# A change to a kernel

A Trainium2 kernel in Tile. Each change is traced through the code before it is run; then its result is given, and at the end why.

## The inputs

From the reference program:

~~~python
kernel_name = 'mk_gnn_ffn_d1_gnn_r8_071fa7'
~~~

The reference program's inputs, by name, type and shape:

~~~text
x: float32 [6250, 256]
src: int32 [100000]
dst: int32 [100000]
edge_attr_96: float32 [100000, 96]
L0_gnn_u: float32 [8, 64]
L0_gnn_W1: float32 [608, 1024]
L0_gnn_b1: float32 [1024]
L0_gnn_W2: float32 [1024, 256]
L0_gnn_b2: float32 [256]
L0_ffn_gate_w: float32 [256, 16]
L0_ffn_gate_b: float32 [16]
L0_ffn_w1: float32 [16, 256, 512]
L0_ffn_b1: float32 [16, 512]
L0_ffn_w2: float32 [16, 512, 256]
L0_ffn_b2: float32 [16, 256]
L0_ffn_gamma: float32 [256]
L0_ffn_beta: float32 [256]
~~~

## The kernel

This version passes the check below. Parts that the changes do not touch are left out, as marked.

~~~python
from contextlib import ExitStack
import concourse.bass as bass
import concourse.tile as tile
from concourse import mybir
from concourse.bass import IndirectOffsetOnAxis, ds
from concourse.masks import make_identity
from concourse._compat import with_exitstack
F32 = mybir.dt.float32
BF16 = mybir.dt.bfloat16
I32 = mybir.dt.int32
U32 = mybir.dt.uint32
AF = mybir.ActivationFunctionType
# ... lines 13 to 16 left out
P = 125
PA = 80
RR = 8
GW = 2
# ... lines 21 to 24 left out
JS = 3
# ... lines 26 to 31 left out
SLOTS = 12
# ... lines 33 to 55 left out
):
    nc = tc.nc
    N, D = x.shape
    E, EF = edge.shape
# ... lines 60 to 64 left out
    EP = P * RR
# ... lines 66 to 81 left out
    assert N == NT * P and E == EJ * P and ER % (E // 100) == 0 and sum(BT) == NT and GW + sum(GR) == NG and sum(IB) == NG
# ... lines 83 to 85 left out
    assert WE % (2 * WB) == 0 and WB * EF <= 512 and N0 == 2 and GW == 2 and WE <= RR * JS and P * GRP[GW - 1][0] <= EP * JR[0] <= ER // 2 and all(i == 1 for i in IB[:GW])
# ... lines 87 to 117 left out
    before = const.tile([128, 128], F32, name="before")
# ... lines 119 to 144 left out
    keep = [di_p.tile([P, RR, j], F32, name="keep%d" % c) for c, j in enumerate(JR)]
    bar = [di_p.tile([P, RR, j], F32, name="bar%d" % c) for c, j in enumerate(JR)]
    kall = di_p.tile([P, len(JR), RR], F32, name="kall")
    rawp = edges.enter_context(tc.tile_pool(name="raw", bufs=2, side="right"))
    chunks = []
    for c, j in enumerate(JR):
        k = -(-j // JS)
        cut = [j * i // k for i in range(k + 1)]
        chunks += [(c, cut[i], cut[i + 1] - cut[i]) for i in reversed(range(k))]
    raws = {}
    def load_edges(i):
        c, s, n = chunks[i]
        e0, J = REG[c]
        raw = rawp.tile([P, RR, JS, EF], F32, name="raw")
        src = edge[e0:e0 + EP * J].rearrange("(p r j) f -> p r j f", p=P, j=J)
        for o, i_ in halves(raw[:, :, :n], src[:, :, s:s + n]):
            nc.sync.dma_start(o.rearrange("p r j f -> p r (j f)"), i_.rearrange("p r j f -> p r (j f)"))
        raws[i] = raw
    rwp = edges.enter_context(tc.tile_pool(name="rw", bufs=2, side="right"))
    ix = edges.enter_context(tc.tile_pool(name="ix", bufs=1, side="right"))
# ... lines 165 to 175 left out
    pTp = banks.enter_context(tc.tile_pool(name="pT", bufs=1, space=PSUM))
# ... lines 177 to 183 left out
    early = rwp.tile([P, RR, JS, 2 * EF], F32, name="rw").rearrange("p r j f -> p (r j f)")
# ... lines 185 to 189 left out
    dis = [ix.tile([P, RR * J + 1], I32, name="di%d" % c) for c, (e0, J) in enumerate(REG)]
# ... lines 191 to 196 left out
    def load_ids(c):
        e0, J = REG[c]
        L, di = RR * J, dis[c]
# ... lines 200 to 204 left out
    def mark_runs(c):
        J = JR[c]
        L, di = RR * J, dis[c]
# ... lines 208 to 212 left out
    def limits():
        nc.vector.tensor_scalar(low, part_i[:100], float(ER // L100), float(P * GRP[GW - 1][0]), op0=OP.is_equal, op1=OP.mult)
        nc.vector.memset(limit, 2.0 * N)
        at_p = ix.tile([100, 1], F32, name="at_p")
        for c in range(len(JR) - 1):
            lo, q = P * GRP[GW + sum(GR[:c + 1]) - 1][0], REG[c][0] // L100 - 1
# ... lines 219 to 221 left out
    def check_order():
        L = L100
        nc.vector.tensor_tensor(viol[:, 0, :], ids100[:, 0:L], ids100[:, 1:L + 1], op=OP.is_gt)
        nc.vector.tensor_tensor(viol[:, 1, :], ids100[:, 0:L], ids100[:, WE:L + WE], op=OP.is_equal)
        nc.vector.scalar_tensor_tensor(viol[:, 1, :], ids100[:, 0:L], float(P * GRP[GW - 1][0]), viol[:, 1, :],
                                       op0=OP.is_ge, op1=OP.mult)
    def check_fit():
        L = L100
        red = ix.tile([100, 3], F32, name="red")
        nc.vector.tensor_reduce(red[:, 0:1], viol.rearrange("p h k -> p (h k)"), AX.X, OP.max)
        nc.vector.tensor_tensor(red[:, 1:2], ids100[:, L - 1:L], limit, op=OP.is_ge)
        nc.vector.tensor_tensor(red[:, 2:3], ids100[:, 0:1], low, op=OP.is_lt)
        ps_v = eps.tile([P, 3], F32, name="ps")
        nc.tensor.matmul(ps_v, ones[:100, :P], red, start=True, stop=True)
        bad = ix.tile([P, 1], F32, name="bad")
        nc.vector.tensor_reduce(bad, ps_v, AX.X, OP.add)
        nc.vector.tensor_scalar(misfit, bad[0:1, :], 1.0, None, op0=OP.min)
        nc.vector.tensor_scalar(shift, bad[0:1, :], 1.0, float(EP * JR[0]), op0=OP.min, op1=OP.mult)
        nc.vector.tensor_scalar(nf, bad, 0.0, None, op0=OP.is_equal)
# ... lines 241 to 250 left out
    def steps():
        for i, (c, s, n) in enumerate(chunks):
# ... lines 253 to 256 left out
            raw, prev = raws.pop(i), prevs.pop(c, None)
            rw = rwp.tile([P, RR, JS, 2 * EF], F32, name="rw")
            bcast = [P, RR, EF]
            for j in reversed(range(n)):
                x_j, su, mx = raw[:, :, j, :], rw[:, :, j, 0:EF], rw[:, :, j, EF:]
# ... lines 262 to 291 left out
        parts, of = [], 0
# ... lines 293 to 298 left out
        for cost, whole, end in steps():
# ... lines 300 to 313 left out
    def chain_runs(c):
        prev = prevs.pop(c)
        ct = chp.tile([P, RR, 2 * EF], F32, name="ct")
        kb, kp, kb2 = (chp.tile([P, RR], F32, name=nm) for nm in ("kbar", "kp", "kbar2"))
        def over_runs():
# ... lines 319 to 323 left out
            run = tuple(a[:, RR - 1, :] for a in prev)
            for h in range(2):
                nc.scalar.copy(ct[:, RR - 1, h * EF:(h + 1) * EF], run[h])
            for r in reversed(range(RR - 1)):
# ... lines 328 to 361 left out
        def to_runs():
            tmp = chp.tile([P, RR, EF], F32, name="tmp")
            for h, k, o0, o1 in ((0, kp, OP.mult, OP.add), (1, kb2, OP.min, OP.max)):
                cs = ct[:, :, h * EF:(h + 1) * EF]
                nc.vector.tensor_tensor(tmp, over_runs.pc[:, None, h * EF:(h + 1) * EF].to_broadcast([P, RR, EF]),
                                        k[:, :, None].to_broadcast([P, RR, EF]), op=o0)
# ... lines 368 to 397 left out
        nc.vector.tensor_scalar(before, row_i, part_i, None, op0=OP.is_gt)
# ... lines 399 to 401 left out
    def node_cols(b):
        g0 = sum(IB[:b])
        return GRP[g0 + IB[b] - 1][0], GRP[g0][1]
    def find_block(t):
        junk = ix.tile([P, NBK], BF16, name="junk")
        nc.scalar.activation(junk, b1r, AF.Sign, scale=-1.0, bias=nhalf[:, t:t + 1], accum_out=acc1[:, t:t + 1])
    def take_blocks(a, z):
# ... lines 409 to 412 left out
        for t in reversed(range(a, z)):
# ... lines 414 to 417 left out
    def find_edge(t):
        junk = ix.tile([P, NBK], BF16, name="junk")
        nc.scalar.activation(junk[:, :KB], gbs_.pop(t), AF.Sign, scale=-1.0, bias=nhalf[:, t:t + 1],
                             accum_out=acc2[:, t:t + 1])
    ends = {}
    def bounds(b):
        a, z = node_cols(b)
        n = z - a
        cols = slice(a, z)
        nc.vector.tensor_scalar(rp[:, cols], acc2[:, cols], float(KB), 0.5, op0=OP.add, op1=OP.mult)
        nc.vector.scalar_tensor_tensor(rp[:, cols], blk_f[:, cols], float(KB), rp[:, cols], op0=OP.mult, op1=OP.add)
        ends[b] = ps_e = pGp.tile([P, GS * NE], F32, name="pg")
        nc.tensor.matmul(ps_e[:, :n], sh, rp[:, cols], start=True, stop=False)
        nc.tensor.matmul(ps_e[:, :n], wrap, rp[:, a + 1:z + 1], start=False, stop=True)
    def counts(b):
        a, z = node_cols(b)
        cols = slice(a, z)
        cnt = ix.tile([P, GS * max(IB)], F32, name="cnt")[:, 0:z - a]
        nc.vector.tensor_sub(cnt, ends[b], rp[:, cols])
        nc.vector.scalar_tensor_tensor(cnt, cnt, nf, cnt_f[:, cols], op0=OP.mult, op1=OP.add)
        nc.vector.tensor_scalar(ne_n[:, cols], cnt, 1.0, None, op0=OP.min)
        nc.vector.tensor_scalar(rc_n[:, cols], cnt, 1.0, None, op0=OP.max)
        nc.vector.reciprocal(rc_n[:, cols], rc_n[:, cols])
        if b < GW:
            nc.vector.tensor_scalar(nw[:, a - W0:z - W0], ne_n[:, cols], nf, None, op0=OP.mult)
    W0 = GRP[GW - 1][0]
# ... lines 444 to 447 left out
    def index_windows(g):
        a, z = GRP[g]
        n = z - a
        def tmp(name):
            return ix.tile([P, GS * max(IB)], F32, name=name)[:, 0:n]
        end, at_f, thr = tmp("end"), tmp("f"), tmp("m")
        nc.vector.tensor_copy(end, ends[g][:, :n])
        ends[g] = end
        nc.vector.tensor_scalar(at_f, end, float(-WE), 0.0, op0=OP.add, op1=OP.max)
        nc.vector.tensor_scalar(win_i[:, a - W0:z - W0], at_f, float(EF), None, op0=OP.mult)
        nc.vector.tensor_sub(thr, rp[:, a:z], at_f)
        G[g]["mk"] = mk = ix.tile([P, GS, 2, WE], F32, name="mk", bufs=2)
        nc.vector.tensor_tensor(mk[:, :n, 0], row_i[:P, None, 0:WE].to_broadcast([P, n, WE]),
                                thr[:, :, None].to_broadcast([P, n, WE]), op=OP.is_ge)
        nc.vector.tensor_scalar(mk[:, :n, 1], mk[:, :n, 0], 2.0, -1.0, op0=OP.mult, op1=OP.add)
        nc.vector.tensor_scalar(mk[:, :n, 1], mk[:, :n, 1], BIG, None, op0=OP.mult)
        G[g]["at"] = ld.tile([P, GS, 128 * (KC - DC + 1)], F32, name="at")
    def take_window(g, i, w):
        j = GRP[g][0] - W0 + i
        nc.gpsimd.indirect_dma_start(out=w.rearrange("p k f -> p (k f)"), out_offset=None, in_=flat,
                                     in_offset=IndirectOffsetOnAxis(ap=win_i[:, j:j + 1], axis=0))
        G[g].setdefault("win", []).append(w)
# ... lines 470 to 495 left out
        nc.vector.tensor_reduce(G[g]["at"][:, i, 0:EF], G[g]["pw"][i].rearrange("p (k f) -> p f k", f=EF), AX.X, OP.add)
# ... lines 497 to 509 left out
    def mean_window(g, i):
        t = GRP[g][0] + i
        mean(G[g]["at"][:, i, :], rc_n[:, t:t + 1])
    def index_nodes(b):
        a, z = node_cols(b)
# ... lines 515 to 519 left out
        end = tmp("end")
# ... lines 521 to 559 left out
    def stats_x(g, half):
        a, z = GRP[g]
        n, xt = z - a, G[g]["xt"]
        if half == 0:
            G[g]["mv"] = sm.tile([P, GS, 2], F32, name="mva")
        for i in range(n)[half * 2:half * 2 + 2]:
            bs = sm.tile([P, 6], F32, name="bsa")
            nc.vector.bn_stats(bs, xt[:, i, :])
            nc.vector.bn_aggr(G[g]["mv"][:, i, :], bs)
    def root_x(g):
        n = GRP[g][1] - GRP[g][0]
        G[g]["rs"] = rs = sm.tile([P, GS], F32, name="rsa")
        nc.scalar.activation(rs[:, :n], G[g]["mv"][:, :n, 1], AF.Sqrt, bias=eps_t)
    def scale_x(g):
        n = GRP[g][1] - GRP[g][0]
        rs, mv = G[g]["rs"], G[g]["mv"]
        G[g]["nb"], G[g]["rs1"] = nb, rs1 = sm.tile([P, GS], F32, name="nba"), sm.tile([P, GS], F32, name="rs1")
        nc.vector.reciprocal(rs[:, :n], rs[:, :n])
        nc.vector.scalar_tensor_tensor(nb[:, :n], mv[:, :n, 0], -1.0, rs[:, :n], op0=OP.mult, op1=OP.mult)
        nc.vector.tensor_scalar(rs1[:, :n], rs[:, :n], 1.0, None, op0=OP.add)
    def norm_x(g):
        n = GRP[g][1] - GRP[g][0]
        G[g]["xn"] = xn = wk.tile([P, GS, D], F32, name="xn", bufs=1)
        for i in range(n):
            nc.scalar.activation(xn[:, i, :], G[g]["xt"][:, i, :], AF.Identity, scale=G[g]["rs"][:, i:i + 1],
                                 bias=G[g]["nb"][:, i:i + 1])
# ... lines 586 to 595 left out
            G[g]["at"] = ld.tile([P, GS, 128 * (KC - DC + 1)], F32, name="at")
# ... lines 597 to 619 left out
        pT = pTp.tile([128, GS * P], F32, name="pT")
# ... lines 621 to 676 left out
        pT = pTp.tile([128, GS * P], F32, name="pT")
# ... lines 678 to 750 left out
        for nm, bufs in (("tb", 1), ("wp", 3), ("xg", 4), ("bk", 3)):
# ... lines 752 to 862 left out
        pX = pTp.tile([128, DC, 2, 128], F32, name="pT")
# ... lines 864 to 871 left out
            nc.vector.tensor_copy(to_i, xb[:, :, D + 1])
        else:
            far = MB["xg"].tile([128, 2], F32, name="far")
            nc.vector.tensor_scalar(far, MB["half"], MB["seen"][:, b - NA:b - NA + 1], float(2 * N), op0=OP.is_lt, op1=OP.mult)
            nc.vector.tensor_tensor(to_i, xb[:, :, D + 1], far, op=OP.add)
    def run_block(b, end):
        xT, wt, xb = (BL[b][nm] for nm in ("xT", "wt", "xb"))
        hb = MB["bk"].tile([128, FC, SB], F32, name="hb")
        pB = [acc().rearrange("p (h r) -> p h r", h=2) for _ in range(FC // 2)]
        for half in range(2):
            for i in range(FC // 2):
                m = 2 * i + half
                for k in range(DC):
                    nc.tensor.matmul(pB[i][:, half, :], wt[:, k * FF + m * 128:k * FF + (m + 1) * 128], xT[:, k, :],
                                     start=(k == 0), stop=(k == DC - 1))
                bias = wt[:, B1O + m:B1O + m + 1]
                if half:
                    nc.vector.tensor_scalar(hb[:, m, :], pB[i][:, 1, :], bias, 0.0, op0=OP.add, op1=OP.max)
                else:
                    nc.scalar.activation(hb[:, m, :], pB[i][:, 0, :], AF.Relu, bias=bias)
            if half == 0 and b + 1 < end:
                turn_block(b + 1)
        pY = acc().rearrange("p (h d) -> p h d", h=2)
        order = [2 * i + half for half in range(2) for i in range(FC // 2)]
        for h in range(2):
            for m in order:
                nc.tensor.matmul(pY[:, h, :], hb[:, m, h * 128:(h + 1) * 128], wt[:, W2O + m * D:W2O + (m + 1) * D],
                                 start=(m == order[0]), stop=(m == order[-1]))
        yb = MB["bk"].tile([128, 2, D], F32, name="yb")
        nc.vector.tensor_tensor(yb, pY, xb[:, :, 0:D], op=OP.add)
        for h in range(2):
            nc.scalar.activation(yb[:, h, :], yb[:, h, :], AF.Copy, scale=xb[:, h, D:D + 1])
            d = nc.gpsimd.indirect_dma_start(out=y_d[:, :],
                                             out_offset=IndirectOffsetOnAxis(ap=BL[b]["to"][:, h:h + 1], axis=0),
                                             in_=yb[:, h, :], in_offset=None, bounds_check=2 * N - 1, oob_is_err=False)
            tc.declare_no_dep(d.ins, group="back", reason="each row has a place of its own")
            tc.add_to_no_dep_group("back", d.ins)
            nc.gpsimd.memset(gap, 0.0)
        if b + 3 < end:
            load_block(b + 3)
    tasks = []
    def at_slot(T, fn, *a, cost=0.0):
        tasks.append((T, len(tasks), fn, a, cost))
    stream = edge_stream()
    cuts = []
    def edges_until(c):
        while not stored[c]:
            tell_pe(True)
            next(stream, None)
    def run_edges(us):
        while us > 0:
            tell_pe(True)
            us -= next(stream) or 0.0
    region = [None] * GW + [c for c, k in enumerate(GR) for _ in range(k)]
    for g, (a, z) in enumerate(GRP):
        B, n = SLOTS * g, z - a
        for m in range(HC):
            at_slot(B + m, hidden, g, m)
        for i in range(n):
            at_slot(B + HC + i, output, g, i)
    for g, (a, z) in enumerate(GRP):
        B, n = SLOTS * g, z - a
        if g:
            if g > 1:
                at_slot(max(0, B - 20), take_x, g)
                at_slot(B - 14, stats_x, g, 0, cost=1.2)
                at_slot(B - 13, stats_x, g, 1, cost=1.2)
            if g > 1:
                at_slot(B - 11, root_x, g)
                at_slot(B - 10, scale_x, g, cost=0.5)
            at_slot(B - 9, norm_x, g)
            for i in range(n):
                if g >= GW:
                    late = 3 if g == GW else 0
                    at_slot(B - 10 + late + i // 2, take_edges, region[g], g, i)
                    at_slot(B - 9 + late + i // 2, take_carry, region[g], g, i)
                else:
                    for h in range(2):
                        at_slot(2 * i + h, cut_window, g, i, h * WE // 2, (h + 1) * WE // 2, None)
                        at_slot(2 * i + 1 + h, sum_half, g, i, h)
# ... lines 952 to 958 stand in the diff
            for i in range(n if g >= GW else 0):
                at_slot(B - (4 if g == GW else 6) + i // 2, join_edges, g, i, cost=0.6)
                at_slot(B - (4 if g == GW else 5) + i // 2, mask_edges, g, i)
            for k in range(DC, KC + 1):
                at_slot(B - 3 + k - DC + (1 if g == GW and k < DC + 2 else 0), turn, g, k)
        for i in range(n):
            at_slot(B + HC + 1 + i, residual, g, i, cost=1.1)
        early = GS - n
        at_slot(B + SLOTS + 1 - early, root_b, g)
        at_slot(B + SLOTS + 2 - early, scale_b, g, cost=0.3)
        at_slot(B + SLOTS + 3, norm_b, g)
        for k in range(DC):
            at_slot(B + SLOTS + 4 + k, turn_b, g, k)
        at_slot(B + SLOTS + 6, logits, g)
        at_slot(B + SLOTS + 7, choose, g, cost=2.2)
        at_slot(B + SLOTS + 8, rank, g, cost=1.3)
        at_slot(B + SLOTS + 9, rank_2, g)
        at_slot(B + SLOTS + 10, place, g, cost=1.5)
        for i in range(n):
            at_slot(B + SLOTS + 11 + i // 2, send, g, i)
    T = SLOTS * (NG - 3) + 21
    at_slot(T, open_experts)
    at_slot(T, count_full)
    at_slot(T + 1, table_full)
    at_slot(T + 3, table_full_2)
    for b in range(3):
        at_slot(T + 4 + b, load_block, b)
    T = SLOTS * (NG - 1) + HC + GRP[-1][1] - GRP[-1][0]
    at_slot(T, turn_block, 0)
    for b in range(NA):
        at_slot(T + 1.6 * b, run_block, b, NB)
    at_slot(T + 13, count_all)
    at_slot(T + 14, table_rest)
    at_slot(T + 15, table_rest_2)
    at_slot(T + 16, open_x1)
    assert 1.6 * (NA - 3) > 16
    for b in range(GW, len(IB)):
        a, z = node_cols(b)
        U = max(0, SLOTS * (sum(IB[:b]) - 1) - 10 - (z - a))
        for i, t in enumerate(reversed(range(a, z))):
            if b > GW:
                at_slot(U + i, find_block, t)
            at_slot(U + i + GS + 3, find_edge, t)
        for t0 in range(z - GS, a - GS, -GS):
            t1 = t0 + GS
            at_slot(U + z - t1 + GS, take_blocks, max(t0, a), t1, cost=0.5)
        T = max(0, SLOTS * sum(IB[:b]) - (13 if b == GW else 12))
        at_slot(T, bounds, b, cost=0.4)
        at_slot(T + 1, index_nodes, b, cost=4.0)
        at_slot(T + 1, counts, b, cost=1.0)
    def fill_rows():
        nc.vector.memset(fill[:, D + 1:], float(2 * N))
        for h in range(SB // 128):
            nc.gpsimd.dma_start(xg_d.rearrange("(e n) d -> n e d", n=N)[h * 128:(h + 1) * 128],
                                fill[:, None, :].to_broadcast([128, NE, DR]))
    at_slot(4, fill_rows)
    def loads_1():
        take_x(0)
        nc.sync.dma_start(w1x, w1[0:KC * 128].rearrange("(k p) h -> p k h", p=128))
        for q in range(4):
            nc.sync.dma_start(w1r[q * KR:(q + 1) * KR],
                              w1[KC * 128:KC * 128 + KR].rearrange("k (j m n) -> k m j n", m=4, n=128)[:, q])
        take_x(1)
        load_ids(0)
    def loads_2():
        nc.gpsimd.dma_start(w1u, w1[D + 3 * EF:D + 3 * EF + GF])
        nc.gpsimd.dma_start(u0, u[0:1].rearrange("a g -> g a"))
        nc.gpsimd.dma_start(b1c, b1.rearrange("(k p) -> p k", p=128))
    def loads_3():
        nc.sync.dma_start(b2b, bass.AP(tensor=b2.tensor, offset=b2.offset, ap=[[0, P], [1, D]]))
        nc.sync.dma_start(gws, gate_w.rearrange("(k p) e -> p k e", p=128))
        nc.sync.dma_start(gbs, bass.AP(tensor=gate_b.tensor, offset=gate_b.offset, ap=[[0, P], [1, NE]]))
    def global_part():
        ps_u = eps.tile([128, HC], F32, name="ps")
        for m in range(HC):
            nc.tensor.matmul(ps_u[:, m:m + 1], w1u[:, m * 128:(m + 1) * 128], u0, start=True, stop=True)
        nc.vector.tensor_add(c1, ps_u, b1c)
    def windows_of(t, n):
        t = t.rearrange("p r j f -> p (r j f)")
        return [t[:, h * WE * EF:(h + 1) * WE * EF].rearrange("p (k f) -> p k f", f=EF) for h in range(n)]
    a, z = GRP[0]
    a1, z1 = GRP[1]
    base.append(chp.tile([P, RR, 2 * EF], F32, name="ct").rearrange("p r f -> p (r f)")[:, 0:(NT - W0) * 2 * EF]
                .rearrange("p (t f) -> p t f", f=2 * EF))
    w1u = wk.tile([P, GS, D], F32, name="xn", bufs=1).rearrange("p i d -> p (i d)")[:GF, 0:HID]
    cut_x = windows_of(xrp.tile([P, GS, 2, DR], F32, name="xr"), 1)[0]
    cut_w = w2s[:P].rearrange("p k d -> p (k d)")[:, 0:WE * EF].rearrange("p (k f) -> p k f", f=EF)
    with tc.manual_schedule():
        load_all_ids()
        loads_1()
        nc.gpsimd.memset(base[0], 0.0)
        loads_2()
        more_constants()
        limits()
# ... lines 1053 to 1084 stand in the diff
        space = chp.tile([P, RR, EF], F32, name="tmp").rearrange("p r f -> p (r f)")
        et, ob = space[:, 0:EF + 1], space[:, P:P + 2 * (EF + 1)].rearrange("p (h f) -> p h f", h=2)
        far, df = space[0:1, P:2 * P], space[0:1, 3 * P:4 * P]
        dt_ = space[0:1, 4 * P:5 * P].bitcast(I32)
        dst_v = dst.rearrange("(a b) -> a b", b=P)
        for lo in range(0, N, NC):
            sums = [wk.tile([128, KC + 1, GS * P], F32, name="inT").rearrange("p k n -> p (k n)")[:EF + 1] for _ in range(2)]
            nc.vector.memset(sums[0], 0.0)
            nc.vector.memset(sums[1], -BIG)
            with tc.For_i(0, EJ, 1) as i:
                nc.vector.memset(et[:, EF:], 1.0)
                nc.sync.dma_start(et[:, 0:EF], edge[ds(i * P, P), :])
                nc.sync.dma_start(dt_, dst_v[ds(i, 1), :])
                pt = pTp.tile([128, GS * P], F32, name="pT")[:EF + 1, :P]
                nc.tensor.transpose(pt, et, ident[:P, :P])
                nc.vector.tensor_scalar(df, dt_, float(-lo), None, op0=OP.add)
                nc.vector.tensor_scalar(far, df, 0.0, float(2 * N), op0=OP.is_lt, op1=OP.mult)
                nc.vector.tensor_add(df, df, far)
                nc.vector.tensor_scalar(dt_, df, float(NC), None, op0=OP.min)
                with tc.For_i(0, P, 5) as j0:
                    for j in range(5):
                        v = nc.vector.value_load(dt_[0:1, ds(j0 + j, 1)], min_val=0, max_val=NC)
                        for h, op in ((0, OP.add), (1, OP.max)):
                            nc.vector.tensor_tensor(sums[h][:, ds(v, 1)], sums[h][:, ds(v, 1)], pt[:, ds(j0 + j, 1)], op=op)
            for n0 in range(0, min(NC, N - lo), P):
                n = min(P, NC - n0, N - lo - n0)
                po = acc(P)[:, 0:D]
                for h in range(2):
                    nc.tensor.transpose(po[:n, h * (EF + 1):(h + 1) * (EF + 1)], sums[h][:, n0:n0 + n],
                                        ident[:EF + 1, :EF + 1])
                nc.scalar.copy(ob[:n].rearrange("p h f -> p (h f)"), po[:n, 0:2 * (EF + 1)])
                nc.sync.dma_start(rows_d[lo + n0:lo + n0 + n, :].rearrange("p (h f) -> p h f", h=2), ob[:n, :, 0:EF])
                for t in range((lo + n0) // P, (lo + n0 + n - 1) // P + 1):
                    q0, q1 = max(lo + n0, t * P), min(lo + n0 + n, (t + 1) * P)
                    nc.sync.dma_start(cnt_f[q0 - t * P:q1 - t * P, t:t + 1], ob[q0 - lo - n0:q1 - lo - n0, 0, EF:])
        nc.sync.dma_start(base[0], rows_d[W0 * P:NT * P].rearrange("(i p) f -> p i f", p=P))
        nc.vector.tensor_scalar(nw, cnt_f[:, W0:], 1.0, None, op0=OP.min)
# ... lines 1122 to 1135 stand in the diff
            cut = (cut_w, cut_x)[i]
            cut_window_2(0, i, WE // 2, WE, cut)
            cut_window(0, i, 0, WE // 2, cut)
            for half in range(2):
                sum_window(0, i, cut, half)
        for i in range(z - a):
            max_window(0, i)
            add_window(0, i)
            mask_window(0, i)
            mean_window(0, i)
        counts(1)
        nc.sync.dma_start(w2s, w2.rearrange("(k p) d -> p k d", p=128))
        for k in range(DC, KC + 1):
            turn(0, k)
        cuts += [cut_x]
        for i in range(2):
            load_edges(i)
        for c in range(1, len(JR)):
            load_ids(c)
        keep_x(0)
        tasks.sort(key=lambda t: t[:2])
        T, credit = 0, SLOT
        clock[0] = 0
        for slot, _, fn, args, cost in tasks:
            while slot > T:
                tell_pe()
                while credit > 0 and T >= SLOTS * (GW - 1) - 3:
                    cost_e = next(stream, None)
                    if cost_e is None:
                        break
                    credit -= cost_e
                g = min(T // SLOTS, NG - 1)
                T, credit = T + 1, min(credit, 0.0) + SLOT * (GRP[g][1] - GRP[g][0]) / GS
                clock[0] = T
            if fn is take_edges:
                edges_until(args[0])
            fn(*args)
            credit -= cost
        for b in range(NA, NS):
            run_block(b, NS)
            if b % 4 == 0 and b // 4 - NA // 4 - 1 <= len(BATCH) // 2:
                load_x1()
    with tc.If(nc.values_load(MB["more"][0:1, 0:1]) != 0):
        with tc.manual_schedule():
            for b in range(NS, min(NB, NS + 3)):
                load_block(b)
            turn_block(NS)
            for b in range(NS, NB):
                run_block(b, NB)
    MB["pools"].close()
    banks.close()
    X1, gmb, btb = MB["X1"], MB["gmb"], MB["btb"]
    with tc.tile_pool(name="yl", bufs=5) as yl, tc.tile_pool(name="ft", bufs=3) as ft, \
            tc.tile_pool(name="py", bufs=8, space=PSUM) as py, \
            tc.tile_pool(name="fm", bufs=max(BT) + 2) as fm, tc.manual_schedule():
        ys, outs, sums = {}, {}, {}
        def load_y(k):
            n = BT[k]
            ys[k] = [yl.tile([P, max(BT), D], F32, name="yk%d" % c)[:, 0:n] for c in range(2)]
            for c in range(2):
                for o, i in halves(ys[k][c], of_batch(y_d[c * N:(c + 1) * N, :], k)):
                    nc.sync.dma_start(o, i)
        def add_y(k):
            ps = []
            for i in range(BT[k]):
                if i % 2 == 0:
                    bank = py.tile([P, 2, D], F32, name="py")
                ps.append(bank[:, i % 2, :])
                for c in range(2):
                    nc.tensor.matmul(ps[i], ident[:P, :P], ys[k][c][:, i, :], start=(c == 0), stop=(c == 1))
            ys.pop(k)
            sums[k] = ps
        def stats_y(k):
            n, ps = BT[k], sums[k]
            mv = fm.tile([P, max(BT), 2], F32, name="mvc")[:, 0:n]
            rs, nb = (fm.tile([P, max(BT)], F32, name=nm)[:, 0:n] for nm in ("rsc", "nbc"))
            for i in range(n):
                bs = fm.tile([P, 6], F32, name="bsc")
                nc.vector.bn_stats(bs, ps[i])
                nc.vector.bn_aggr(mv[:, i, :], bs)
# ... lines 1216 to 1274 left out
~~~

## The check

Each version is built for the chip and then run in the instruction-level simulator with its race detector on. The run must end, and the outputs must be finite and agree with the reference within bounds. A version can fail by a data race, a semaphore race, a deadlock, NaN or inf, wrong values, a read of memory that it has not written, or a refusal by the build. The simulator fills memory that was never written with NaN and refuses most reads of bytes that still belong to an earlier tile. Tile gives a tile its slot at its first write; tiles of one tag take their slots in the order in which the code first writes them, while other ready work may be reordered; a deadlock over slots is found when the kernel is built.

## Change 1, to the kernel above

~~~diff
--- before.py
+++ after.py
@@ -952,7 +952,7 @@
                     at_slot(2 * i + 1, max_window, g, i, cost=4.7)
                     at_slot(2 * i + 2, add_window, g, i, cost=0.9)
                     at_slot(2 * i + 2, mask_window, g, i, cost=0.4)
-                    at_slot(2 * i + 3, mean_window, g, i)
+                    at_slot(min(2 * i + 5, SLOTS - 2), mean_window, g, i)
             at_slot(B - 7, keep_x, g)
             for k in range(DC):
                 at_slot(B - 6 + k, turn, g, k)
@@ -1053,32 +1053,14 @@
         nc.scalar.copy(gap, eps_t[0:1])
         nc.vector.memset(fill, 0.0)
         block_starts()
+        check_order()
         for t in reversed(range(a, z)):
             find_block(t)
         take_blocks(a, z)
         for t in reversed(range(a1, z1)):
             find_block(t)
+        check_fit()
         take_blocks(a1, z1)
-        check_order()
-        check_fit()
-        global_part()
-        stats_x(0, 0)
-        for t in reversed(range(*node_cols(GW))):
-            find_block(t)
-        for t in reversed(range(a, z)):
-            find_edge(t)
-        bounds(0)
-        index_windows(0)
-        for i in range(z - a):
-            take_window(0, i, windows_of(rawp.tile([P, RR, JS, EF], F32, name="raw"), 1)[0])
-        root_x(0)
-        scale_x(0)
-        norm_x(0)
-        stats_x(1, 0)
-        stats_x(1, 1)
-        root_x(1)
-        scale_x(1)
-        loads_3()
         bad_v = nc.values_load(misfit[0:1, 0:1])
     with tc.If(bad_v != 0):
         NC = (KC + 1) * GS * P - 1
@@ -1122,14 +1104,32 @@
         for t in range(NT - W0):
             nc.vector.tensor_scalar(base[0][:, t, :], base[0][:, t, :], nw[:, t:t + 1], None, op0=OP.mult)
     with tc.manual_schedule():
-        counts(0)
+        stats_x(0, 0)
+        for t in reversed(range(a, z)):
+            find_edge(t)
+        bounds(0)
+        index_windows(0)
+        for i in range(z - a):
+            take_window(0, i, windows_of(rawp.tile([P, RR, JS, EF], F32, name="raw"), 1)[0])
+        root_x(0)
         for t in reversed(range(a1, z1)):
             find_edge(t)
+        scale_x(0)
+        norm_x(0)
         bounds(1)
         index_windows(1)
         for h in range(2):
             for w in windows_of(rwp.tile([P, RR, JS, 2 * EF], F32, name="rw"), 2):
                 take_window(1, len(G[1].get("win", [])), w)
+        counts(0)
+        stats_x(1, 0)
+        stats_x(1, 1)
+        root_x(1)
+        scale_x(1)
+        global_part()
+        loads_3()
+        for t in reversed(range(*node_cols(GW))):
+            find_block(t)
         for k in range(DC):
             turn(0, k)
         for i in range(z - a):
~~~

### Trace

1. The hunks.
 - Hunk 1: `mean_window` for g=1 moves from slot `2*i+3` to `min(2*i+5, 10)` (SLOTS=12). It touches tile `at` and `rc_n`.
 - Hunk 2: `check_order()` moves before the `find_block` loop and `check_fit()` before the second `take_blocks`. Everything from `global_part()` to `loads_3()` leaves the pre-If block.
 - Hunk 3: that work reappears after the If, in a new order: `norm_x(0)`, `bounds(1)`, `index_windows(1)`, the takes, `counts(0)`, then `stats_x(1,…)`, `global_part()`, `loads_3()`, `find_block`. It touches tags `xn`, `end`, `f`, `m`, `mk`, `cnt`, `pg`, `ps`, `raw`, `rw`.

2. Hunk 1: does `turn` read before the mean is written? For g=1, B=12, and `turn` is at `B - 3 + k - DC`: slot 9 for k=DC, slot 10 for k=DC+1. Means fall at 5, 7, 9, 10 for i=0..3. Within a slot, tasks sort by registration, and means are registered before `turn`. So only i=3 at slot 10 follows `turn` k=DC at slot 9. Whether k=DC covers the mean's columns depends on `mean` and `turn`, which are left out. The sum sits at `[:, i, 0:EF]`; the mean's place is unseen, so this stays open and carries no verdict.

3. Hunk 2: do the checks have their inputs? `load_all_ids()` and `limits()` still precede `check_order()`. `viol` is written there and read in `check_fit()`. `limit` and `low` come from `limits()`. `misfit` is written by `tensor_scalar(misfit, bad[0:1, :], …)` before `nc.values_load(misfit…)`, and `nf` before its reader `counts(0)`. These close.

4. Does the fallback If need moved work? Its printed body uses `cnt_f`, `base[0]`, `nw`, `rows_d` and fresh tiles. It writes `nw` before reading it. No read of `rp`, `ends` or `c1` appears in the printed lines.

5. Tag `xn`: `w1u = wk.tile([P, GS, D], F32, name="xn", bufs=1)` is written by `loads_2()` and read by `global_part()`: `nc.tensor.matmul(ps_u[:, m:m + 1], w1u[…], u0, …)`. `norm_x(0)` takes `wk.tile(…, name="xn", bufs=1)`, the same single slot. Formerly `global_part()` came first. Now `norm_x(0)`'s activation needs the slot while the last reader of `w1u` is still ahead in the code. The ScalarE write therefore waits for a PE matmul issued later. Could PE reach it? Before it PE has `bounds(0)` and `bounds(1)`, whose `acc2` comes from `find_edge`, written ahead of `norm_x(0)` on ScalarE. With separate engine streams this alone might resolve; with strict code order it would not.

6. Tag `end`: `index_windows(0)` does `end = tmp("end")`, where `tmp` is `ix.tile(…, name=name)` in pool `ix` with `bufs=1`, and then `ends[g] = end`. `counts(0)` reads it: `nc.vector.tensor_sub(cnt, ends[b], rp[:, cols])`. In the old order `counts(0)` preceded `index_windows(1)`. Now `index_windows(1)` first writes its own `end` by `nc.vector.tensor_copy(end, ends[g][:, :n])`. One slot exists, held by end(0) until all its accessors finish, `counts(0)` included.

7. Both sides of that are VectorE: the copy in `index_windows(1)` waits for a `tensor_sub` that stands behind it in the same stream. Under `tc.manual_schedule()` the code's order is the issue order, and the Trainium skill states that the VectorE queue is strict FIFO. No other engine can free the slot. A way out would be lifting `counts(0)` ahead: it needs `ends[0]`, `rp`, `nf`, `cnt_f`, all available, so only a scheduler that reorders would escape. The manual block does not suggest that.

8. Other tags in the moved work: `f` and `m` of group 0 are last read within `index_windows(0)`. `mk` has `bufs=2`, so group 1 gets a second slot. `cnt` is used first by `counts(0)`, then `counts(1)`. For `raw` (2 slots), `load_edges` comes after the windows are consumed. `pg` of group 0 is last read by the copy into `end`. None adds a cycle.

9. Weighing: the certain fault is the single-slot `end` tag, whose next write precedes its old tile's last read on one engine; `xn` is a second inversion of the same kind, met earlier in the code. Both would appear as slot deadlocks when the kernel is built, ahead of any values. The open mean placement would come later. The forecast is a deadlock.

Verdict before the run: it deadlocks (chance of passing: 9 in 100).

### Result

The version deadlocked.

~~~text
DeadlockException: Deadlock detected!
Tile end_999 (needed by I-1002, InstTensorCopy from kernel.py::454) is waiting for a slot of tag 'end' (without tag= or offset=, a tile's tag is its name) of pool 'ix' (bufs=1); all of that tag's slots are held by end_956.
Tile pT_1078 (needed by I-1079, InstMatmult from kernel.py::626) is waiting for a slot of tag 'pT' (without tag= or offset=, a tile's tag is its name) of pool 'pT' (bufs=1); all of that tag's slots are held by pT_1074.
If the tiles on a line above must be live at the same time, raise bufs= for their tag or give some of them another tag.
  line 1271, in kernel: with _tile.TileContext(nc) as tc:
~~~

## Trying a fix

Steps 6 and 7 found it: end_956 is group 0's `end`, still due to `counts(0)`, and I-1002 is group 1's `tensor_copy` into end_999. The pT_1078 line likely follows, pT_1074's evacuation standing behind that stuck copy. `counts(0)` must precede `index_windows(1)`.

~~~diff
--- before.py
+++ after.py
@@ -1118,9 +1118,9 @@
         norm_x(0)
         bounds(1)
+        counts(0)
         index_windows(1)
         for h in range(2):
             for w in windows_of(rwp.tile([P, RR, JS, 2 * EF], F32, name="rw"), 2):
                 take_window(1, len(G[1].get("win", [])), w)
-        counts(0)
         stats_x(1, 0)
         stats_x(1, 1)
~~~

With `counts(0)` first, the last read of group 0's `end` stands ahead of group 1's first write on VectorE. No tile or space is added, and `cnt` keeps its order. The `xn` wait should resolve, since `global_part()` on PE needs nothing behind `norm_x(0)` on ScalarE. The open risk is the later `mean_window` against `turn`, whose columns are not printed, along with unseen pool depths. A pass is likely. Chance of passing: 83 in 100.

The patched version passed the check.

The pass confirms that the early last read frees the slot and that nothing else stood in the way, `xn` included; the `pT` line went with it, as the try had guessed from left-out lines. The patched version was not run on a chip. The patch cures the fault for the check and gives up only the place of `counts(0)` behind group 1's index work and takes. Hunk 1 was not tested alone.

## Why change 1 failed

The deciding rule comes from the message and the code: with one slot, and both instructions in the order of one engine under `tc.manual_schedule()`, the old tile's last reader must come before the next tile's first write. Before the change the same lines were safe because `counts(0)` opened the block after the If, ahead of `index_windows(1)`.

On a chip. The build stops while the instructions are being ordered, so no program exists and nothing reaches a chip.

The trace in hindsight. Steps 6 and 7 decided it: one `end` slot, with the next copy ahead of the old tile's last read on VectorE.

Step 9 is false in "Both would appear as slot deadlocks": the message lists `end` and `pT`, and no `xn`. Step 5 had already traced the way out: PE needs only `bounds(0)` and `bounds(1)` first, whose `find_edge` inputs stand ahead of `norm_x(0)`, so `global_part()` can release the slot. Its "of the same kind" is false too: for `end` both instructions stand in VectorE's order, while for `xn` the waiting write is on ScalarE and the last read is on PE. The patched version keeps `norm_x(0)` ahead of `global_part()` and passes, so that order is no deadlock.

The trace did not foresee the `pT` line. Step 2 left the mean's slot open on left-out lines; the patched version keeps `min(2 * i + 5, SLOTS - 2)` and passes the check.

To carry over. When calls are reordered under `tc.manual_schedule()`, check for each tag that the last use of the tile whose slot is wanted (the previous tile where `bufs=1`), including one reached through a saved handle such as `ends[g]`, does not wait for the next tile's first write. On the same engine that last use must precede the write; on another engine it may stand later in the code, as the read of `w1u` does, if neither it nor anything ahead of it on its engine depends on that write or on anything behind that write on the write's engine.
